# State-space convolution block with gated projection, normalisation and routed expert feed-forward

A Trainium2 kernel in raw Bass, and a series of changes to it. Each change is traced through the code, then its result is given.

The kernel projects the hidden states, runs a state-space convolution by Toeplitz matmuls and carried states, and gates the result. An eight-quad loop then transposes the gated tiles on the tensor engine, copies them out of PSUM, adds the centred residual projection, normalises each row, picks experts and scatters the rows to a DRAM table. A second loop takes 39 blocks of 128 dispatched rows through load, transpose, up matmul, ReLU, down matmul, residual and layer normalisation. The tensor, scalar, vector, sync and GPSIMD engines each run one in-order program. Named semaphores with cumulative counts order the engines' uses of the eight PSUM banks and the SBUF rings.

## The inputs

The reference program's inputs, by name, type and shape:

~~~text
L0_attn_hidden_states: float32 [8, 512, 128]
L0_attn_W_in: float32 [512, 128]
L0_attn_conv_w: float32 [256, 4]
L0_attn_conv_b: float32 [256]
L0_attn_log_dt: float32 [256]
L0_attn_log_A_real: float32 [256, 8]
L0_attn_A_imag: float32 [256, 8]
L0_attn_C_re: float32 [256, 8]
L0_attn_C_im: float32 [256, 8]
L0_attn_D: float32 [256]
L0_attn_W_out: float32 [128, 256]
L0_ffn_gate_w: float32 [8, 128]
L0_ffn_gate_b: float32 [8]
L0_ffn_expert_bias: float32 [8]
L0_ffn_w1: float32 [8, 128, 512]
L0_ffn_b1: float32 [8, 512]
L0_ffn_w2: float32 [8, 512, 128]
L0_ffn_b2: float32 [8, 128]
~~~

## The kernel

This version passes the check below. Parts that the changes do not touch are left out, as marked.

~~~python
import math
from contextlib import ExitStack
import numpy as np
import concourse.bass as bass
from concourse import mybir
F32 = mybir.dt.float32
I32 = mybir.dt.int32
U32 = mybir.dt.uint32
ALU = mybir.AluOpType
ACT = mybir.ActivationFunctionType
AX = mybir.AxisListType
P = 128
BATCH, SEQ, DM = 8, 512, 128
CHAN, STATES, TAPS = 256, 8, 4
EXPERTS, DFF = 8, 512
TOKENS = BATCH * SEQ
CHUNK = P
CHUNKS = SEQ // CHUNK
TILES = TOKENS // P
PAIRS = TILES // 2
GH = 8
STRIPS, STRIP = 4, 32
PAIR = GH // STRIPS
GROUPS = CHAN // GH
LAGS = CHUNKS - 1
SCOLS = LAGS * BATCH
KLEN = CHUNK + 1
KROW = 2 * CHUNK
BLOCKS = TILES + EXPERTS - 1
REGION = TOKENS + P
EMPTY_ROW = EXPERTS // 2 * REGION
SLOT_ROWS = EMPTY_ROW + P
FILL_ROWS = 7
FILL_TURNS = SLOT_ROWS // P // FILL_ROWS
FILLS = (5, 5, 5, 4)
KINDS = EXPERTS + 1
MANY = 1000.0
PHASES = ((4, 8), (6, 16))
assert all(blocks <= 4 * quads - (EXPERTS - 1) and blocks % 4 == 0 for quads, blocks in PHASES)
QUADS = TILES // 4
SHORT_PAUSE, PAUSED_STORES = 128, 24
ROW = DM + 4
TOKEN_COL = DM
NO_TOKEN = 1 << 17
MAGNITUDE = 0x7fffffff
FCH = DFF // P
EPS = 1e-5
MAGIC = float(1.5 * 2 ** 23)
TWO_PI = 6.2831850
QUARTER = float(math.pi / 2)
TURN = float(1.0 / (2.0 * math.pi))
T_SLOTS = 8
LAG_ORDER = (3, 1, 2)
X_BANKS, Z_BANKS = (4, 5, 0, 1), (2, 3, 6, 7)
LEAD = 3
WARMING = 3
A_BATCH = 4
XPAD = TAPS - 1
FIRST = 2 * GH
EARLY = 14
UP_BANKS, SLOT_BANKS, DOWN_BANKS = (0, 1, 4, 5), (2, 3), (6, 7)
AHEAD = 2
HT_LEAD, F1_LEAD = 3, 2
ROWS_RING, OUT_RING, STAGE_RING, DEEP = 12, 12, 4, 4
PAIRED = BLOCKS - 5
# ... lines 66 to 68 left out
def wait_past(engine, semaphore, count):
    if not isinstance(count, int) or count > 0:
        engine.wait_ge(semaphore, count)
def wait_apart(engine, semaphore, count):
    if not isinstance(count, int) or count > 0:
        engine.wait_ge(semaphore, count)
        engine.nop(nofuse=True)
def build(nc, hidden_t, w_in_t, conv_w, conv_b, states, d_skip, w_out, gate_w_t,
          gate_b, expert_bias, w1, b1, w2, b2, out):
    kext = nc.dram_tensor("kernel_rows", [CHAN, KROW], F32).ap()
    rows_dram = nc.dram_tensor("decay_and_turns", [2, P * GROUPS], F32).ap()
    toeplitz = bass.AP(kext.tensor, 0, [[1, P], [KROW, CHAN], [1, CHUNK]])
    slots_dram = nc.dram_tensor("dispatched_rows", [SLOT_ROWS, ROW], F32).ap()
    out_rows = out.rearrange("b l d -> (b l) d")
    ctx = ExitStack()
    with ctx:
        def sb(name, shape, dt=F32):
            return ctx.enter_context(nc.sbuf_tensor(name, shape, dt))
        def sem(name):
            return ctx.enter_context(nc.semaphore(name))
        banks = ctx.enter_context(nc.psum_tensor("banks", [P, 8 * 512], F32))
        bank = [banks[:, i * 512:(i + 1) * 512] for i in range(8)]
        def backwards(i, at, count):
            return bass.AP(banks[:, :].tensor, i * 512 + at, [[8 * 512, P], [CHUNK, count], [-1, CHUNK]])
        X = sb("X", [P, CHAN, TILES])
        Z = sb("Z", [P, CHAN, TILES])
        BR = sb("BR", [P, 3 * 4096])
        CR = sb("CR", [P, GROUPS * KLEN])
        TR = sb("TR", [P, T_SLOTS * GH * CHUNK])
        RE = sb("RE", [P, 4096 + 3840])
        RW, EN = RE[:, 0:4096], RE[:, 4096:]
# ... lines 100 to 108 left out
        XT = sb("XT", [P, A_BATCH, XPAD + SEQ])
# ... lines 110 to 112 left out
        BC = Wx[:, :, :].rearrange("p t c -> p (t c)").rearrange("p (k m c) -> p k m c", k=2, m=4)
        V = Win[:, 0:2 * GH * SCOLS].rearrange("p (k h c) -> p k h c", k=2, h=GH)
# ... lines 115 to 130 left out
        LATE = 2048 + 384
# ... lines 132 to 138 left out
        XG = EN[:, 2816:3328].rearrange("p (k h t) -> p k h t", k=2, h=GH)
        YT = EN[:, 3328:3840].rearrange("p (k c) -> p k c", k=2)
        GT = RW[:, 0:2048].rearrange("p (s k c) -> p s k c", s=2, k=4)
# ... lines 142 to 150 left out
        LG = EN[:, 3712:3744].rearrange("p (k e) -> p k e", k=4)
        first = EN[:, 3744:3776].rearrange("p (k e) -> p k e", k=4)
        top = EN[:, 3776:3784].rearrange("p (i k) -> p i k", i=2)
        def late(at, shape, dt=F32):
            view = CR[:, LATE + 768 + at:LATE + 768 + at + shape]
            return view if dt == F32 else view.bitcast(dt)
# ... lines 157 to 170 left out
        OH = EN[:, 0:80].rearrange("p (s e k) -> p s e k", s=2, e=EXPERTS)
# ... lines 172 to 182 left out
        XS = rows_home[:, 0:ROWS_RING * ROW].rearrange("p (s c) -> p s c", s=ROWS_RING)
        F = rows_home[:, 2048:2048 + OUT_RING * DM].rearrange("p (s c) -> p s c", s=OUT_RING)
        stage_home = Z[:, :, :].rearrange("p t c -> p (t c)")
        WS = stage_home[:, 0:STAGE_RING * DFF].rearrange("p (s c) -> p s c", s=STAGE_RING)
        HT = stage_home[:, 2048:2048 + DEEP * DFF].rearrange("p (s c) -> p s c", s=DEEP)
# ... lines 188 to 303 left out
        LOG_DT, LOG_A, A_IM, C_RE, C_IM = range(5)
        (DT, EA, AR, AI, TURNS, TH, EM1, ER, CM1, WR, WI, T1, T2, PP, QQ, AXX, AYY, MX, RAT, PHI, AMP, DEN, T3,
         T4) = range(24)
        def block_of(step, behind):
            n = step - behind
            return n if 0 <= n < BLOCKS else None
        def table_values(engine, which, n, last):
            return nc.values_load_multi_w_load_instructions(
                which[0:1, n:n + 4] if isinstance(n, int) else which[0:1, bass.ds(n, 4)], engines=[engine.engine], min_val=0, max_val=last,
                skip_runtime_bounds_check_because="the table is counted on the chip and clamped to its range")[1]
        def projected(slot, k):
            at = (k % 2) * (DM + EXPERTS)
            return bank[2 + slot * 2 + k // 2][:, at:at + DM + EXPERTS]
        def all_projected(slot, first_col, cols):
            pair = banks[:, (2 + slot * 2) * 512:(4 + slot * 2) * 512].rearrange("p (b c) -> p b c", b=2)
            return pair[:, :, 0:2 * (DM + EXPERTS)].rearrange("p b (k c) -> p b k c", k=2)[:, :, :, first_col:first_col + cols]
        def quad_of(step, behind):
            n = step - behind
            if not 0 <= n < QUADS:
                return None
            return n, n % 2, (n + A_BATCH) % BATCH
        def stage_weights(queue, n, e):
            wait_past(queue, s_up, n - (STAGE_RING - 1))
            queue.dma_start(WS[:, n % STAGE_RING, :], w1.rearrange("e d f -> (e d) f")[bass.ds(e * P, P), :])\
                 .then_inc(s_ws[n % STAGE_RING], 16)
        def load_batch(queue, b):
            slot = b % A_BATCH
            queue.dma_start(XT[:, slot, XPAD:], hidden_t[:, b, :]).then_inc(s_xt[slot], 16)
        block = ctx.enter_context(nc.Block(no_gpsimd_drain=True))
        @block.sync
        def _(sp):
# ... lines 335 to 355 left out
            for b in range(A_BATCH, BATCH):
                turns = FILLS[b - A_BATCH]
                sp.wait_ge(s_a, (b - A_BATCH) * 2 + 2)
                load_batch(sp, b)
                sp.dma_start(rows_of[:, filled:filled + turns, :],
# ... lines 361 to 366 left out
            def load_toeplitz(r, k):
                group = r * T_SLOTS + k
                if not isinstance(r, int):
                    sp.wait_ge(s_tm, group - (T_SLOTS - 1))
                sp.dma_start(Tring[:, k, :, :], toeplitz[:, bass.ds(group * GH, GH), :]).then_inc(s_t[k], 16)
# ... lines 372 to 379 left out
            sp.dma_start(B1, b1).then_inc(s_b1, 16)
            sp.dma_start(W2.rearrange("p e q -> p (e q)"), w2).then_inc(s_ew, 16)
            sp.dma_start(B2.rearrange("p e d -> p (e d)"), b2.to_broadcast([P, EXPERTS * DM])).then_inc(s_ew, 16)
            for n in range(QUADS - A_BATCH):
                sp.wait_ge(s_o, n * 4 + 4)
                load_batch(sp, n)
            last_row = EMPTY_ROW
            def load_slots(n, row):
                slot, turn = n % ROWS_RING, n // ROWS_RING
                if turn:
                    old = n - ROWS_RING
                    sp.wait_ge(s_out[old % OUT_RING], (old // OUT_RING + 1) * 16)
                sp.dma_start(XS[:, slot, :], slots_dram[bass.ds(row, P), :]).then_inc(s_xs[slot], 16)
            sp.wait_ge(s_be2, 1)
            experts = table_values(sp, bexp, 0, EXPERTS - 1)
            for n in range(STAGE_RING):
                stage_weights(sp, n, experts[n])
            sp.wait_ge(s_first, 1)
            rows = table_values(sp, first_row, 0, last_row)
            sp.wait_ge(s_tp, QUADS * 4)
            ends = [blocks for quads, blocks in PHASES]
            placed = [quads for quads, blocks in PHASES] + [QUADS]
            for n in range(placed[0]):
                sp.wait_ge(s_sc[(n + A_BATCH) % BATCH], 64)
            for n in range(4):
                load_slots(n, rows[n])
            for g in range(4, BLOCKS, 4):
                if g in ends:
                    phase = ends.index(g) + 1
                    sp.wait_ge(s_be2, phase + 1)
                    sp.wait_ge(s_first, phase + 1)
                    for n in range(placed[phase - 1], placed[phase]):
                        sp.wait_ge(s_sc[(n + A_BATCH) % BATCH], 64)
                rows = table_values(sp, first_row, g, last_row)
                experts = table_values(sp, bexp, g, EXPERTS - 1)
# ... lines 415 to 417 left out
            for k in range(OUT_RING):
                sp.wait_ge(s_out[k], 16 * ((BLOCKS - 1 - k) // OUT_RING + 1))
        @block.gpsimd
        def _(pool):
            nc.gpsimd.memset(XT[:, :, 0:XPAD], 0.0).then_inc(s_pad, 1)
            nc.gpsimd.iota(jrow[:, :], [[1, KLEN]], base=0, channel_multiplier=0, allow_small_or_imprecise_dtypes=True)
            nc.gpsimd.iota(tau[:, :], [[CHUNK, LAGS]], base=CHUNK - 1, channel_multiplier=-1,
# ... lines 425 to 459 left out
            def up_or_down(view, first_up, step_up, first_down, step_down):
                pairs = view.rearrange("p (q r) -> p r q", r=2)
                for r, at, step in ((0, first_up, step_up), (1, first_down, step_down)):
                    nc.gpsimd.iota(pairs[:, r, :], [[step, EXPERTS // 2]], base=at, channel_multiplier=0,
                                   allow_small_or_imprecise_dtypes=True)
# ... lines 465 to 485 left out
            def apart(columns):
                pauses[0] += 1
                nc.gpsimd.memset(pause[:, 0:columns], 0.0).then_inc(s_pause, 1)
                pool.wait_ge(s_pause, pauses[0])
            def quad_ready(n):
                wait_apart(pool, s_pos, n + 1)
                wait_apart(pool, s_x1, n + 1)
            def dispatch(n, k):
                batch = (n + A_BATCH) % BATCH
                pool.indirect_dma_start(slots_dram, bass.IndirectOffsetOnAxis(pos[:, batch, k:k + 1], 0),
                                        X1[:, batch, k, :], None).then_inc(s_sc[batch], 16)
# ... lines 497 to 534 left out
        def _(act):
# ... lines 536 to 545 left out
            def c_decay(groups):
                for g in groups:
                    last = nc.scalar.activation(Ctab[:, g, :], jrow[:, :], ACT.Exp, scale=sm[:, AR, g:g + 1])
                last.then_inc(s_ce, 1)
# ... lines 550 to 575 left out
            def state_decay(lag):
                nc.scalar.activation(decay[:, lag, :], decay_row, ACT.Exp, scale=tau[:, lag:lag + 1]).then_inc(s_be, 1)
            def c_sines(half):
                part = turnsC[:, half * 16:half * 16 + 16, :].rearrange("p g j -> p (g j)")
                act.wait_ge(s_ct, half + 1)
                nc.scalar.activation(part, part, ACT.Sin, scale=TWO_PI).then_inc(s_cs, 1)
            def c_turns(half):
                act.wait_ge(s_phi, 1)
                for g in range(half * 16, half * 16 + 16):
                    last = nc.scalar.activation(turnsC[:, g, :], jrow[:, :], ACT.Identity, scale=sm[:, TURNS, g:g + 1],
                                                bias=sm[:, PHI, g:g + 1])
                last.then_inc(s_cl, 1)
            keep_z(0, 0)
            act.wait_ge(s_rowl, 32)
# ... lines 590 to 615 left out
            nc.scalar.activation(ssq[:, 0, 0:1], epscol[:, :], ACT.Silu).then_inc(s_silu, 1)
            nc.scalar.activation(ssq[:, 1, 0:1], epscol[:, :], ACT.Copy).then_inc(s_cc, LEAD)
            keep_z(3, 2)
            def group_input(r, k):
                g = r * 2 + k
                wait_past(act, s_s, g - 1)
                nc.scalar.activation(XG[:, k, :, :], X[:, bass.ds(g * GH, GH), :], ACT.Silu).then_inc(s_xg, 1)
            def group_product(r, k):
                g = r * 2 + k
                wait_past(act, s_y, g)
                nc.scalar.activation(BC[:, k, LAGS, :], Ctab[:, bass.ds(g, 1), 1:KLEN].rearrange("p g j -> p (g j)"),
                                     ACT.Copy).then_inc(s_cc, 1)
                act.wait_ge(s_tm, g + 1)
                later_first = backwards(k, CHUNK - 1, 2)
                nc.scalar.activation(YT[:, k, :].rearrange("p (j u) -> p j u", j=2), later_first, ACT.Copy).then_inc(s_yt, 1)
            act.wait_ge(s_xfirst, 1)
            group_input(0, 0)
# ... lines 633 to 637 left out
            def gate_silu(r):
                part = Z[:, bass.ds(r * 2 * GH, 2 * GH), :].rearrange("p c t -> p (c t)")
                nc.scalar.activation(part, part, ACT.Silu).then_inc(s_zs, 1)
            def groups_and_gate(r):
                for k in range(2):
                    group_product(r, k)
                    group_input(r + 1, k)
                gate_silu(r + 1)
# ... lines 646 to 651 left out
            def copy_gated(s):
                at = quad_of(s, 0)
                if at:
                    n, slot, batch = at
                    wait_past(act, s_o, n * 4 - 4)
                    for j in range(2 if n else 1):
                        act.wait_ge(s_tp, n * 4 + (j * 2 + 2))
                        nc.scalar.activation(GT[:, slot, j * 2:j * 2 + 2, :].rearrange("p k c -> p (k c)"), bank[j],
                                             ACT.Copy).then_inc(s_gt, 1)
            def squares(s):
                at = quad_of(s, 1)
                if at:
                    n, slot, batch = at
                    wait_past(act, s_rs, n - 1)
                    for k in range(4):
                        act.wait_ge(s_o, n * 4 + (k // 2 * 2 + 2))
                        wait_past(act, s_sq, n * 4 + k)
                        nc.scalar.activation(square, projected(slot, k)[:, 0:DM], ACT.Square,
                                             accum_out=ssq[:, slot, k:k + 1]).then_inc(s_sq, 1)
            def deviation(s):
                at = quad_of(s, 1)
                if at:
                    n, slot, batch = at
                    act.wait_ge(s_sq, n * 4 + 4)
                    act.wait_ge(s_sqrt, 1)
                    nc.scalar.activation(sd[:, slot, :], ssq[:, slot, :], ACT.Sqrt, scale=1.0 / DM, bias=epscol[:, :])\
                      .then_inc(s_sd, 1)
            nc.scalar.activation(sd[:, 0, 0:1], epscol[:, :], ACT.Sqrt).then_inc(s_sqrt, 1)
            for s in range(QUADS + 1):
                if s != 1:
                    copy_gated(s)
                squares(s)
                deviation(s)
                if s == 1:
                    copy_gated(s)
            def copy_slots(t, j):
                n = t * DEEP + j
                act.wait_ge(s_ep, n + 1)
                wait_past(act, s_up, n - (DEEP - 1))
                nc.scalar.activation(XsT[:, j % DEEP, :], bank[SLOT_BANKS[j % 2]][:, 0:P], ACT.Copy).then_inc(s_ext, 1)
            def expert_deviations(t, j, part):
                act.wait_ge(s_f4, t * DEEP + (j + 1))
                nc.scalar.activation(esd[:, part], emv[:, part, 1], ACT.Sqrt, bias=epscol[:, :]).then_inc(s_f5, 1)
            def bias_and_relu(t, j, experts):
                n = t * DEEP + j
                act.wait_ge(s_up, n + 1)
                wait_past(act, s_dn, n - (DEEP - 1))
                for c in range(FCH):
                    last = nc.scalar.activation(HT[:, j, c * P:c * P + P], bank[UP_BANKS[j]][:, c * P:c * P + P],
                                                ACT.Relu, bias=B1[:, bass.ds(experts[j] * FCH + c, 1)])
                last.then_inc(s_ht, 1)
            def hidden_turn(t, deviations):
                experts = table_values(act, bexp, t * DEEP, EXPERTS - 1)
                for j in range(DEEP):
                    copy_slots(t, j + 1)
                    if j % 2 and deviations:
                        expert_deviations(t, j - DEEP, slice(j - 1, j + 1))
                    bias_and_relu(t, j, experts)
            act.wait_ge(s_be2, 1)
            nc.scalar.activation(HT[:, 0, 0:1], epscol[:, :], ACT.Copy).then_inc(s_ht, HT_LEAD)
            act.wait_ge(s_ht, HT_LEAD)
            act.wait_ge(s_b1, 16)
            copy_slots(0, 0)
            hidden_turn(0, False)
            hidden_turn(1, True)
            act.wait_ge(s_be2, 2)
            hidden_turn(2, True)
            hidden_turn(3, True)
            act.wait_ge(s_be2, 4)
            turns = BLOCKS // DEEP
            with act.Fori(4, turns) as t:
                hidden_turn(t, True)
            experts = table_values(act, bexp, turns * DEEP, EXPERTS - 1)
            copy_slots(turns, 1)
            bias_and_relu(turns, 0, experts)
# ... lines 727 to 735 left out
        def _(dve):
            steps = [0]
            def done(instruction):
                steps[0] += 1
                instruction.then_inc(s_vstep, 1)
                dve.wait_ge(s_vstep, steps[0])
# ... lines 742 to 763 left out
            def bias(i, k):
                n = i * 4 + k
                dve.wait_ge(s_a, n + 1)
                b = bass.ds(i * 2 + k // 2, 1)
                tt(x_pairs[:, :, k % 2, :, b].rearrange("p c j b -> p j (c b)"),
                   bank[X_BANKS[k]][:, :].rearrange("p (j c) -> p j c", j=2),
                   cbias[:, :].unsqueeze(1).to_broadcast([P, 2, CHAN]), ALU.add).then_inc(s_xb, 1)
            def state_turns(i, step):
                lag = tau[:, LAG_ORDER[i] - 1:LAG_ORDER[i]]
                for half in range(2):
# ... lines 774 to 778 left out
                    if step == 0:
                        ts(cosine.bitcast(I32), row, lag, None, ALU.mult).then_inc(s_bw, 1)
                    elif step == 1:
                        stt(sine, row, lag, cosine.bitcast(I32), ALU.mult, ALU.subtract).then_inc(s_bw, 1)
                    else:
                        ts(cosine.bitcast(U32), sine.bitcast(U32), MAGNITUDE, None, ALU.bitwise_and).then_inc(s_bt, 1)
            dve.wait_ge(s_cb, 16)
            dve.wait_ge(s_const, 1)
# ... lines 787 to 818 left out
            done(tt(v(T1), v(RAT), v(RAT), ALU.mult))
            ts(v(T3), v(T1), 1.0, None, ALU.add).then_inc(s_rat, 1)
            dve.wait_ge(s_rat, 1)
            done(tt(v(T1), v(EA), v(EA), ALU.mult))
# ... lines 823 to 829 left out
            def reflect(condition, about):
                done(ts(v(T2), v(PHI), -2.0, about, ALU.mult, ALU.add))
                done(tt(v(T2), v(T2), v(T1), ALU.mult))
                done(tt(v(PHI), v(PHI), v(T2), ALU.add))
# ... lines 834 to 847 left out
            def c_fraction(half):
                dve.wait_ge(s_cl, half + 1)
                wait_past(dve, s_ct, half)
                part, whole = turnsC[:, half * 16:half * 16 + 16, :], wholeC
                done(ts(whole, part, MAGIC, MAGIC, ALU.add, ALU.subtract))
                tt(part, part, whole, ALU.subtract).then_inc(s_ct, 1)
            def c_table(half):
                part = slice(half * 16, half * 16 + 16)
                dve.wait_ge(s_ce, 2)
                dve.wait_ge(s_cs, half + 1)
                tt(Ctab[:, part, :], Ctab[:, part, :], turnsC[:, part, :], ALU.mult).then_inc(s_c, 1)
# ... lines 859 to 934 left out
            def scale(s):
                at = quad_of(s, 1)
                if at:
                    n, slot, batch = at
                    dve.wait_ge(s_sd, n + 1)
                    nc.vector.reciprocal(rs[:, slot, :], sd[:, slot, :]).then_inc(s_rs, 1)
            def each_expert(a):
                return a.unsqueeze(2).to_broadcast([P, 4, EXPERTS])
            def hot(slot):
                return OH[:, slot, :, 0:4].rearrange("p e k -> p k e")
            def choose(s):
                at = quad_of(s, 1)
                if at:
                    n, slot, batch = at
                    dve.wait_ge(s_o, n * 4 + 4)
                    dve.wait_ge(s_rs, n + 1)
                    tt(LG.rearrange("p (b k) e -> p b k e", b=2), all_projected(slot, DM, EXPERTS),
# ... lines 952 to 968 left out
            def normalize_quad(s):
                at = quad_of(s, 1)
                if at:
                    n, slot, batch = at
                    tt(X1[:, batch, :, 0:DM].rearrange("p (b k) c -> p b k c", b=2), all_projected(slot, 0, DM),
                       rs[:, slot, :].rearrange("p (b k) -> p b k", b=2).unsqueeze(3).to_broadcast([P, 2, 2, DM]),
                       ALU.mult).then_inc(s_x1, 1)
            def places(s):
                at = quad_of(s, 2)
                if at:
                    n, slot, batch = at
                    dve.wait_ge(s_cp, n + 1)
                    wait_past(dve, s_pl, n * 4)
                    counted = bank[6 + slot][:, 0:40].rearrange("p (e k) -> p k e", e=EXPERTS)
                    tt(place, counted[:, 0:4, :], free_row.unsqueeze(1).to_broadcast([P, 4, EXPERTS]), ALU.add).then_inc(s_pl, 1)
                    dve.wait_ge(s_pl, n * 4 + 1)
                    tt(place, place, hot(slot), ALU.mult).then_inc(s_pl, 1)
                    tt(free_row, free_row, counted[:, 4, :], ALU.add).then_inc(s_pl, 1)
                    dve.wait_ge(s_pl, n * 4 + 3)
                    nc.vector.tensor_reduce(posf, place, AX.X, ALU.add).then_inc(s_pl, 1)
                    dve.wait_ge(s_pl, n * 4 + 4)
                    stt(pos[:, batch, :], posf, -1.0, posf, ALU.mult, ALU.max).then_inc(s_pos, 1)
            c = lambda i: cnt[:, i, :]
            blocks, taken = c(1)[:, 0:EXPERTS], c(5)[:, 0:EXPERTS]
            def kinds_of(at, end):
                count = end - at
                shape = [P, count, KINDS]
                return (count, lambda a: a.unsqueeze(1).to_broadcast(shape), brow[:, 0:count].unsqueeze(2).to_broadcast(shape),
                        passed[:, 0:count, :], begun[:, 0:count, :], block_rows[:, 0:count, :])
            def blocks_by_expert(quads, at):
                starts = [0] + [blocks_then for quads_then, blocks_then in PHASES]
                if at:
                    newly = c(0)[:, 0:EXPERTS] if at > starts[1] else taken
                    listed = at - starts[starts.index(at) - 1]
                    done(ts(newly, c(3)[:, 0:EXPERTS], -1.0, float(listed), ALU.mult, ALU.add))
                    done(stt(newly, newly, 0.0, blocks, ALU.max, ALU.min))
                    if at > starts[1]:
                        done(tt(taken, taken, newly, ALU.add))
                dve.wait_ge(s_pl, quads * 4)
                filled = free_row if at != PHASES[0][1] else free_then
                done(stt(blocks, filled, 1.0 / P, full_from[:, 1 if quads == QUADS else 0, :], ALU.mult, ALU.subtract))
                done(ts(blocks, blocks, MAGIC, MAGIC, ALU.add, ALU.subtract))
                if at:
                    done(tt(blocks, blocks, taken, ALU.subtract))
                done(nc.vector.tensor_tensor_scan(c(2), ones[:, 0:1].to_broadcast([P, KINDS]), c(1), 0.0, ALU.mult, ALU.add))
            def experts_of_blocks(at, end):
                count, each_kind, each_block, over, under, rows = kinds_of(at, end)
                tt(c(3), c(2), c(1), ALU.subtract)
                done(tt(over, each_kind(c(2)), each_block, ALU.is_le))
                tt(under, each_kind(c(3)), each_block, ALU.is_le)
                done(nc.vector.tensor_reduce(bexpf[:, 0:count], over, AX.X, ALU.add))
                ts(bexp[:, at:end], bexpf[:, 0:count], EXPERTS - 1.0, None, ALU.min).then_inc(s_be2, 2 if at == PHASES[-1][1] else 1)
                if at:
                    done(tt(c(4), c(3), c(5), ALU.subtract))
            def rows_of_kinds(at, end):
                count, each_kind, each_block, over, under, rows = kinds_of(at, end)
                tt(c(4), c(4) if at else c(3), back, ALU.mult)
                done(tt(under, under, over, ALU.subtract))
                done(tt(c(4), c(4), base, ALU.add))
            def rows_of_blocks(at, end):
                count, each_kind, each_block, over, under, rows = kinds_of(at, end)
                done(tt(rows, row_steps[:, 0:count, :], each_kind(c(4)), ALU.add))
                done(tt(rows, rows, under, ALU.mult))
                done(nc.vector.tensor_reduce(bstart[:, 0:count], rows, AX.X, ALU.add))
                nc.vector.tensor_copy(first_row[:, at:end], bstart[:, 0:count]).then_inc(s_first, 1)
                dve.wait_ge(s_first, 1 + sum(at >= blocks_then for quads_then, blocks_then in PHASES))
            dve.wait_ge(s_yc, GROUPS + LEAD)
            dve.wait_ge(s_cconst, 2)
# ... lines 1037 to 1042 left out
            dve.wait_ge(s_tp, 4)
            nc.vector.tensor_copy(GT[:, 0, 2:4, :].rearrange("p k c -> p (k c)"), bank[1]).then_inc(s_gt, 1)
            for s in range(QUADS + 2):
                if s != QUADS:
                    places(s)
                scale(s)
                choose(s)
                if s == QUADS:
                    places(s)
                normalize_quad(s)
                if s - 1 == PHASES[0][0]:
                    blocks_by_expert(PHASES[0][0], 0)
                    experts_of_blocks(0, PHASES[0][1])
                    rows_of_kinds(0, PHASES[0][1])
                    rows_of_blocks(0, PHASES[0][1])
                if s - 1 == PHASES[1][0]:
                    nc.vector.tensor_copy(free_then, free_row).then_inc(s_free, 1)
                    dve.wait_ge(s_free, 1)
            blocks_by_expert(PHASES[1][0], PHASES[0][1])
            experts_of_blocks(PHASES[0][1], PHASES[1][1])
            rows_of_kinds(PHASES[0][1], PHASES[1][1])
            rows_of_blocks(PHASES[0][1], PHASES[1][1])
            dve.wait_ge(s_ew, 32)
            dve.wait_ge(s_be2, 1)
            def second_bias(n, e):
                slot = n % OUT_RING
                dve.wait_ge(s_ep, n + 1)
                wait_past(dve, s_out[slot], n // OUT_RING * 16)
                tt(F[:, slot, :], XS[:, n % ROWS_RING, 0:DM], B2[:, bass.ds(e, 1), :].rearrange("p e d -> p (e d)"), ALU.add)\
                  .then_inc(s_f2, 1)
            def residual(n):
                slot = n % OUT_RING
                dve.wait_ge(s_dn, n + 1)
                dve.wait_ge(s_f2, n + 1)
                tt(F[:, slot, :], bank[DOWN_BANKS[n % 2]][:, 0:P], F[:, slot, :], ALU.add).then_inc(s_f1, 1)
            def deviations_then(n):
                return n // 2 + 1 if n < PAIRED else PAIRED // 2 + n - PAIRED + 1
            def scales_of(n):
                part = slice(n % DEEP, n % DEEP + (2 if n < PAIRED else 1))
                dve.wait_ge(s_f5, deviations_then(n))
                nc.vector.reciprocal(ers[:, part], esd[:, part]).then_inc(s_f6, 1)
            def normalize(n):
                slot, deep = n % OUT_RING, n % DEEP
                dve.wait_ge(s_f6, deviations_then(n))
                ts(F[:, slot, :], F[:, slot, :], emv[:, deep, 0:1], ers[:, deep:deep + 1], ALU.subtract, ALU.mult)\
                  .then_inc(s_f7, 1)
            def moments(n):
                slot, deep = n % OUT_RING, n % DEEP
                dve.wait_ge(s_f1, n + (F1_LEAD + 1))
                nc.vector.bn_stats(est[:, deep, :], F[:, slot, :]).then_inc(s_f3, 1)
            def mean_and_variance(n):
                deep = n % DEEP
                wait_apart(dve, s_f3, n + 1)
                nc.vector.bn_aggr(emv[:, deep, :], est[:, deep, :]).then_inc(s_f4, 1)
            experts = table_values(dve, bexp, 0, EXPERTS - 1)
            second_bias(0, experts[0])
            for new in range(BLOCKS):
# ... lines 1100 to 1107 left out
                    mean_and_variance(new)
                    normalize(new - 1)
                else:
                    mean_and_variance(new)
                if new == 0:
                    blocks_by_expert(QUADS, PHASES[1][1])
                elif new == 1:
                    experts_of_blocks(PHASES[1][1], BLOCKS + 1)
                elif new == 2:
                    rows_of_kinds(PHASES[1][1], BLOCKS + 1)
                elif new == 3:
                    rows_of_blocks(PHASES[1][1], BLOCKS + 1)
                if new + 1 < BLOCKS:
                    if new % 4 == 3:
                        if new + 1 == PHASES[0][1]:
                            dve.wait_ge(s_be2, 2)
                        elif new + 1 == PHASES[1][1]:
                            dve.wait_ge(s_be2, 4)
                        experts = table_values(dve, bexp, new + 1, EXPERTS - 1)
                    second_bias(new + 1, experts[(new + 1) % 4])
            scales_of(BLOCKS - 1)
            normalize(BLOCKS - 1)
        @block.tensor
        def _(pe):
            mm = nc.tensor.matmul
            def project_gates(k, j, slot):
                at = XPAD + (k % 2 * 2 + j) * CHUNK
                return mm(bank[Z_BANKS[k]][:, j * CHAN:(j + 1) * CHAN], XT[:, slot, at:at + CHUNK], Win[:, CHAN:],
                          start=True, stop=True)
            def project(i, k):
                n = i * 4 + k
                batch = i * 2 + k // 2
                slot = batch % A_BATCH
                pe.wait_ge(s_xt[slot], (batch // A_BATCH + 1) * 16)
                wait_past(pe, s_xb, n - 3)
                wait_past(pe, s_z, n - 3)
# ... lines 1144 to 1152 left out
                def project_z(j):
                    return project_gates(k, j, slot)
                if n < PAIRS - 1:
                    for j in range(2):
                        last = project_x(j)
                        if n >= 2:
                            last = project_z(j)
                    last.then_inc(s_a, 1)
                else:
                    project_x(0)
# ... lines 1163 to 1170 left out
            for j in range(2):
                mm(bank[6 + j][:, :], one_row[:, :], cw_row[:, j * 512:j * 512 + 512], start=True, stop=True).then_inc(s_cwb, 1)
            pe.wait_ge(s_win, 16)
            pe.wait_ge(s_xt[0], 16)
            for k in range(2):
                for j in range(2):
# ... lines 1177 to 1185 left out
            for q in range(4):
                for strip in range(4):
                    for half in range(2):
                        g = half * 16 + strip * 4 + q
                        last = mm(bank[half][strip * 32:strip * 32 + 32, 0:CHUNK], Sel[:, g, :], Ctab[:, g, 0:CHUNK],
                                  start=(q == 0), stop=(q == 3))
            last.then_inc(s_kp, 1)
            for i, k in steps[13:]:
                project(i, k)
            def sum_states(r, k):
# ... lines 1196 to 1202 left out
                for lag in range(LAGS):
                    cols = SCOLS - lag * BATCH
                    for strip in range(STRIPS):
                        at = slice(strip * STRIP, (strip + 1) * STRIP)
                        last = mm(out_s[at, :, lag * BATCH:], BC[:, k % 2, lag, at],
                                  xg[:, strip * PAIR:(strip + 1) * PAIR, 0:cols], start=(lag == 0), stop=(lag == LAGS - 1))
                last.then_inc(s_s, 1)
            def convolve(r, k):
                g = r * T_SLOTS + k
# ... lines 1212 to 1216 left out
                for h in range(GH):
                    at, part = h // 4 * P, h % 4 * TILES
                    last = mm(yt[part:part + TILES, at:at + P], xg[:, h, :], Tring[:, k, h, :], start=True, stop=True)
                last.then_inc(s_tm, 1)
            def finish(r, k):
                g, slot = r * T_SLOTS + k, k % 2
# ... lines 1223 to 1230 left out
                mm(y[:, 0:GH * TILES].rearrange("p (h t) -> p h t", h=GH)[:, :, BATCH:], BC[:, slot, LAGS, :],
                   V[:, slot, :, :], start=False, stop=True).then_inc(s_y, 1)
            pe.wait_ge(s_xb, PAIRS - 1)
            pe.wait_ge(s_z, PAIRS - 1)
# ... lines 1235 to 1243 left out
            pe.wait_ge(s_late, 64)
            mm(bank[2][:, 0:EXPERTS], centre[:, 0:DM], gwT[:, :], start=True, stop=True).then_inc(s_gwp, 1)
            finish(GROUPS // T_SLOTS - 1, T_SLOTS - 1)
            pe.wait_ge(s_gw, 1)
            pe.wait_ge(s_wo, 16)
            for j in range(2):
                last = mm(bank[3][:, j * (DM + EXPERTS):(j + 1) * (DM + EXPERTS)], w_out_d[:, j * P:j * P + P], centre[:, :],
                          start=True, stop=True)
            last.then_inc(s_wop, 1)
            pe.wait_ge(s_yc, GROUPS + LEAD)
            def transpose_gated(s):
                at = quad_of(s, 0)
                if at:
                    n, slot, batch = at
                    for k in range(4):
                        wait_past(pe, s_gt, n * 2 + (k // 2 - 1))
                        for j in range(2):
                            at = (k % 2) * 256 + j * P
                            last = nc.tensor.transpose(bank[k // 2][:, at:at + P], X[:, j * P:j * P + P, batch + k * BATCH],
                                                       ident[:, :])
                        last.then_inc(s_tp, 1)
            def output_projection(s):
                at = quad_of(s, 1)
                if at:
                    n, slot, batch = at
                    wait_past(pe, s_x1, n - 1)
                    wait_past(pe, s_sq, (n - 1) * 4)
                    pe.wait_ge(s_wox, 1)
                    pe.wait_ge(s_xt[batch % A_BATCH], 32 + 16 * (batch < A_BATCH))
                    for k in range(4):
                        pe.wait_ge(s_gt, n * 2 + (k // 2 + 1 if n else 2))
                        at = XPAD + k * CHUNK
                        mm(projected(slot, k), XT[:, batch % A_BATCH, at:at + CHUNK], centre[:, :], start=True, stop=False)
                        for j in range(2):
                            last = mm(projected(slot, k), GT[:, slot, k, j * P:j * P + P], Wo[:, j, :], start=False,
                                      stop=(j == 1))
                        last.then_inc(s_o, 1)
            def count(s):
                at = quad_of(s, 2)
                if at:
                    n, slot, batch = at
                    pe.wait_ge(s_oh, n + 1)
                    pe.wait_ge(s_oc, 2)
                    wait_past(pe, s_pl, (n - 1) * 4)
                    counted = bank[6 + slot][:, 0:40]
                    mm(counted, before[:, :], OH[:, slot, :, :].rearrange("p e k -> p (e k)"), start=True, stop=False)
                    pe.wait_ge(s_upto, n + 1)
                    mm(counted, ones[:, :], upto[:, slot, :], start=False, stop=True).then_inc(s_cp, 1)
            pe.wait_ge(s_cconst, 2)
            for s in range(QUADS + 1):
                if s != 1:
                    transpose_gated(s)
                if s == 2:
                    count(s)
                output_projection(s)
                if s == 1:
                    transpose_gated(s)
                if s != 2:
                    count(s)
            def transpose_slots(r, m):
                n, slot = r * ROWS_RING + m, m % ROWS_RING
                pe.wait_ge(s_xs[slot], (r + (m // ROWS_RING + 1)) * 16)
                wait_past(pe, s_ext, n - 1)
                nc.tensor.transpose(bank[SLOT_BANKS[m % 2]][:, 0:P], XS[:, slot, 0:DM], ident[:, :]).then_inc(s_ep, 1)
            def up(r, m):
                n, stage = r * ROWS_RING + m, m % STAGE_RING
                pe.wait_ge(s_ws[stage], (r * (ROWS_RING // STAGE_RING) + (m // STAGE_RING + 1)) * 16)
                pe.wait_ge(s_ext, n + 1)
                wait_past(pe, s_ht, n + (HT_LEAD - 3))
                for c in range(FCH):
                    last = mm(bank[UP_BANKS[m % 4]][:, c * P:c * P + P], WS[:, stage, c * P:c * P + P], XsT[:, m % DEEP, :],
                              start=True, stop=True)
                last.then_inc(s_up, 1)
            def down(r, m, experts):
                n = r * ROWS_RING + m
                pe.wait_ge(s_ht, n + (HT_LEAD + 1))
                pe.wait_ge(s_f1, n + (F1_LEAD - 1))
                e = bass.ds(experts[m % 4], 1)
                for c in range(FCH):
                    last = mm(bank[DOWN_BANKS[m % 2]][:, 0:P], HT[:, m % DEEP, c * P:c * P + P],
                              W2[:, e, c * DM:(c + 1) * DM].rearrange("p e d -> p (e d)"),
                              start=(c == 0), stop=(c == FCH - 1))
                last.then_inc(s_dn, 1)
            pe.wait_ge(s_sq, (QUADS - 1) * 4)
            pe.wait_ge(s_x1, QUADS - 1)
            transpose_slots(0, 0)
            transpose_slots(0, 1)
            up(0, 0)
            count(QUADS + 1)
            pe.wait_ge(s_ew, 32)
            pe.wait_ge(s_be2, 1)
            pe.wait_ge(s_sq, QUADS * 4)
            pe.wait_ge(s_x1, QUADS)
            transpose_slots(0, 2)
            up(0, 1)
            pe.wait_ge(s_pl, QUADS * 4)
            with pe.Fori(0, BLOCKS // ROWS_RING) as r:
                pe.wait_ge(s_be2, r + 1)
                for m in range(ROWS_RING):
                    if m == 4:
                        pe.wait_ge(s_be2, r + 2)
                    transpose_slots(r, m + 3)
                    up(r, m + 2)
                    if m % 4 == 0:
                        experts = table_values(pe, bexp, r * ROWS_RING + m, EXPERTS - 1)
                    down(r, m, experts)
            tail = BLOCKS // ROWS_RING
            up(tail, 2)
            experts = table_values(pe, bexp, BLOCKS - 3, EXPERTS - 1)
            for m in range(3):
                down(tail, m, experts)
_ORDER = ("hidden_t", "w_in_t", "conv_w", "conv_b", "states", "d_skip",
          "w_out", "gate_w_t", "gate_b", "expert_bias", "w1", "b1", "w2", "b2")
def kernel(**inputs):
    import numpy as _np
    import concourse.bacc as _bacc
# ... lines 1360 to 1362 left out
    def by_group(x):
        return x.reshape((GH, GROUPS) + x.shape[1:]).swapaxes(0, 1).reshape(x.shape)
    def by_state(x):
        x = x.reshape(STRIPS, PAIR, GROUPS, STATES).transpose(0, 1, 3, 2).reshape(STRIPS, 1, PAIR * STATES, GROUPS)
        return _np.concatenate([x, x], axis=1).reshape(P, GROUPS)
# ... lines 1368 to 1389 left out
    for name in _ORDER:
        x = _np.ascontiguousarray(laid[name])
        arrays[name] = x
        args.append(nc.dram_tensor(name, x.shape, _mybir.dt.from_np(x.dtype), kind="ExternalInput").ap())
    args.append(nc.dram_tensor("out", (BATCH, SEQ, DM), F32, kind="ExternalOutput").ap())
# ... lines 1395 to 1398 left out
~~~

## The check

Each version is built for the chip and then run in the instruction-level simulator with its race detector on. The run must end, and the outputs must be finite and agree with the reference within bounds. A version can fail by a data race (a PSUM bank conflict among them), a semaphore race, a deadlock, NaN or inf, wrong values, a read of memory that it has not written, or a refusal by the build. The simulator fills memory that was never written with NaN and refuses most reads of bytes that still belong to an earlier tile.

## Change 1, to the kernel above

~~~diff
--- before.py
+++ after.py
@@ -1264,7 +1264,24 @@
                         last.then_inc(s_tp, 1)
             def output_projection(s):
                 at = quad_of(s, 1)
-                if at:
+                if at and at[0] < 2:
+                    n, slot, batch = at
+                    pe.wait_ge(s_wox, 1)
+                    pe.wait_ge(s_xt[batch % A_BATCH], 32 + 16 * (batch < A_BATCH))
+                    def unchanged(k):
+                        at = XPAD + k * CHUNK
+                        mm(projected(slot, k), XT[:, batch % A_BATCH, at:at + CHUNK], centre[:, :], start=True, stop=False)
+                    unchanged(0)
+                    unchanged(2)
+                    for k in range(4):
+                        if k % 2:
+                            unchanged(k)
+                        pe.wait_ge(s_gt, n * 2 + (k // 2 + 1 if n else 2))
+                        for j in range(2):
+                            last = mm(projected(slot, k), GT[:, slot, k, j * P:j * P + P], Wo[:, j, :], start=False,
+                                      stop=(j == 1))
+                        last.then_inc(s_o, 1)
+                elif at:
                     n, slot, batch = at
                     wait_past(pe, s_x1, n - 1)
                     wait_past(pe, s_sq, (n - 1) * 4)
~~~

For the first two quads, `output_projection` issues the `centre` matmuls of `k` 0 and 2 before it waits on `s_gt`, and those of `k` 1 and 3 just before their `GT` matmuls. Two things are to be checked: whether each `start=True` matmul finds no other accumulation group open in its bank, and whether the banks written ahead of the `s_gt` wait have no reader left.

`projected(slot, k)` lies in bank `2 + slot * 2 + k // 2`, so `k` 0 and 1 share one bank and `k` 2 and 3 the next. `unchanged(0)` and `unchanged(2)` open groups in different banks: 2 and 3 for quad 0, 4 and 5 for quad 1. `unchanged(1)` is issued behind the stopping `GT` matmul of `k` 0, and `unchanged(3)` behind that of `k` 2. The Trainium skill's "PSUM — Partial Sum Buffer" says a group's first matmul clears the written-bits of its whole bank but leaves the data. The neighbouring sum is already complete, so it keeps its value.

Quad 1 follows `transpose_gated(2)`, which has awaited `s_gt` 4, the largest count quad 1 asks for. Quad 0 writes bank 2 behind `pe.wait_ge(s_gw, 1)` and bank 3 behind `pe.wait_ge(s_wox, 1)`, the waits ahead of its reads of `centre[:, :]` and `Wo`; the lines that copy out the products that `s_gwp` and `s_wop` report from those banks are left out. `pe.wait_ge(s_yc, GROUPS + LEAD)` also stands ahead.

The dropped `s_x1` and `s_sq` waits had counts of 0 or less, for which `wait_past` emits nothing.

Verdict: it passes the check.

Result: the version passed the check.

## Change 2, on top of change 1

~~~diff
--- before.py
+++ after.py
@@ -317,6 +317,7 @@
         def all_projected(slot, first_col, cols):
             pair = banks[:, (2 + slot * 2) * 512:(4 + slot * 2) * 512].rearrange("p (b c) -> p b c", b=2)
             return pair[:, :, 0:2 * (DM + EXPERTS)].rearrange("p b (k c) -> p b k c", k=2)[:, :, :, first_col:first_col + cols]
+        first_turned = bank[UP_BANKS[1]][:, 0:P]
         def quad_of(step, behind):
             n = step - behind
             if not 0 <= n < QUADS:
@@ -678,17 +679,19 @@
                       .then_inc(s_sd, 1)
             nc.scalar.activation(sd[:, 0, 0:1], epscol[:, :], ACT.Sqrt).then_inc(s_sqrt, 1)
             for s in range(QUADS + 1):
-                if s != 1:
+                if s not in (1, 2):
                     copy_gated(s)
                 squares(s)
                 deviation(s)
-                if s == 1:
+                if s in (1, 2):
                     copy_gated(s)
-            def copy_slots(t, j):
+            def copy_slots(t, j, turned=None):
                 n = t * DEEP + j
+                if turned is None:
+                    turned = bank[SLOT_BANKS[j % 2]][:, 0:P]
                 act.wait_ge(s_ep, n + 1)
                 wait_past(act, s_up, n - (DEEP - 1))
-                nc.scalar.activation(XsT[:, j % DEEP, :], bank[SLOT_BANKS[j % 2]][:, 0:P], ACT.Copy).then_inc(s_ext, 1)
+                nc.scalar.activation(XsT[:, j % DEEP, :], turned, ACT.Copy).then_inc(s_ext, 1)
             def expert_deviations(t, j, part):
                 act.wait_ge(s_f4, t * DEEP + (j + 1))
                 nc.scalar.activation(esd[:, part], emv[:, part, 1], ACT.Sqrt, bias=epscol[:, :]).then_inc(s_f5, 1)
@@ -703,7 +706,8 @@
             def hidden_turn(t, deviations):
                 experts = table_values(act, bexp, t * DEEP, EXPERTS - 1)
                 for j in range(DEEP):
-                    copy_slots(t, j + 1)
+                    if deviations or j:
+                        copy_slots(t, j + 1)
                     if j % 2 and deviations:
                         expert_deviations(t, j - DEEP, slice(j - 1, j + 1))
                     bias_and_relu(t, j, experts)
@@ -711,7 +715,8 @@
             nc.scalar.activation(HT[:, 0, 0:1], epscol[:, :], ACT.Copy).then_inc(s_ht, HT_LEAD)
             act.wait_ge(s_ht, HT_LEAD)
             act.wait_ge(s_b1, 16)
-            copy_slots(0, 0)
+            copy_slots(0, 0, first_turned)
+            copy_slots(0, 1, first_turned)
             hidden_turn(0, False)
             hidden_turn(1, True)
             act.wait_ge(s_be2, 2)
@@ -1053,6 +1058,7 @@
                 if s - 1 == PHASES[0][0]:
                     blocks_by_expert(PHASES[0][0], 0)
                     experts_of_blocks(0, PHASES[0][1])
+                if s - 2 == PHASES[0][0]:
                     rows_of_kinds(0, PHASES[0][1])
                     rows_of_blocks(0, PHASES[0][1])
                 if s - 1 == PHASES[1][0]:
@@ -1117,7 +1123,7 @@
                     rows_of_kinds(PHASES[1][1], BLOCKS + 1)
                 elif new == 3:
                     rows_of_blocks(PHASES[1][1], BLOCKS + 1)
-                if new + 1 < BLOCKS:
+                if new + 1 < PAIRED - 1:
                     if new % 4 == 3:
                         if new + 1 == PHASES[0][1]:
                             dve.wait_ge(s_be2, 2)
@@ -1125,6 +1131,15 @@
                             dve.wait_ge(s_be2, 4)
                         experts = table_values(dve, bexp, new + 1, EXPERTS - 1)
                     second_bias(new + 1, experts[(new + 1) % 4])
+                elif new <= PAIRED:
+                    early = 2 * new - PAIRED + 3
+                    if early % 4 == 3:
+                        second_bias(early, experts[3])
+                        experts = table_values(dve, bexp, early + 1, EXPERTS - 1)
+                        second_bias(early + 1, experts[0])
+                    else:
+                        for n in (early, early + 1):
+                            second_bias(n, experts[n % 4])
             scales_of(BLOCKS - 1)
             normalize(BLOCKS - 1)
         @block.tensor
@@ -1308,15 +1323,12 @@
                     mm(counted, ones[:, :], upto[:, slot, :], start=False, stop=True).then_inc(s_cp, 1)
             pe.wait_ge(s_cconst, 2)
             for s in range(QUADS + 1):
-                if s != 1:
+                if s not in (1, 2):
                     transpose_gated(s)
-                if s == 2:
-                    count(s)
                 output_projection(s)
-                if s == 1:
+                if s in (1, 2):
                     transpose_gated(s)
-                if s != 2:
-                    count(s)
+                count(s)
             def transpose_slots(r, m):
                 n, slot = r * ROWS_RING + m, m % ROWS_RING
                 pe.wait_ge(s_xs[slot], (r + (m // ROWS_RING + 1)) * 16)
@@ -1349,18 +1361,20 @@
             count(QUADS + 1)
             pe.wait_ge(s_ew, 32)
             pe.wait_ge(s_be2, 1)
-            pe.wait_ge(s_sq, QUADS * 4)
-            pe.wait_ge(s_x1, QUADS)
             transpose_slots(0, 2)
             up(0, 1)
-            pe.wait_ge(s_pl, QUADS * 4)
             with pe.Fori(0, BLOCKS // ROWS_RING) as r:
                 pe.wait_ge(s_be2, r + 1)
                 for m in range(ROWS_RING):
                     if m == 4:
                         pe.wait_ge(s_be2, r + 2)
                     transpose_slots(r, m + 3)
+                    if m == 0:
+                        pe.wait_ge(s_sq, QUADS * 4)
+                        pe.wait_ge(s_x1, QUADS)
                     up(r, m + 2)
+                    if m == 0:
+                        pe.wait_ge(s_pl, QUADS * 4)
                     if m % 4 == 0:
                         experts = table_values(pe, bexp, r * ROWS_RING + m, EXPERTS - 1)
                     down(r, m, experts)
~~~

The change has `copy_slots` read blocks 0 and 1 from `first_turned`, reorders step 2, delays the first block rows and late tensor-engine waits, and pairs the last `second_bias` calls. Two things are to be checked: whether `transpose_slots` writes blocks 0 and 1 where `copy_slots` reads them, and whether the `s_sq` and `s_x1` waits still precede every write to the last quad's banks.

`transpose_slots` still writes `bank[SLOT_BANKS[m % 2]][:, 0:P]`: block 0 goes to bank 2 and block 1 to bank 3. `copy_slots(0, 0, first_turned)` and `copy_slots(0, 1, first_turned)` read `bank[UP_BANKS[1]][:, 0:P]`, which is bank 1. Those 128 columns were last written by `transpose_gated(7)` with `k` 2 and `j` 0, from `X` for batch 3. The next writer of bank 1, `up(0, 1)`, awaits `s_ext` 2, so both copies see the old gated tile. Counts 1 and 2 of `s_ep` report only the transposes in banks 2 and 3. `XsT` slots 0 and 1 therefore receive the same gated data, and neither receives its block.

Quad 7 has slot 1 and uses banks 4 and 5. Ahead of the `s_sq` and `s_x1` waits the block transposes write banks 2 and 3, and `up(0, 0)` and `up(0, 1)` write banks 0 and 1. The first write to bank 4 is `up(0, 2)`, behind both waits, so that place holds.

The reads are ordered and finite, but the feed-forward of blocks 0 and 1 works on gated activations, and those output rows are wrong.

Verdict: it gives wrong values.

Result: the version gave wrong values.

~~~text
output 0 (8, 512, 128): relative error 5.829e-02 (under 2e-2 is asked for); farthest at (6, 31, 33): -1.3861347436904907 for -0.21258503198623657
~~~

## Change 3, on top of change 1

~~~diff
--- before.py
+++ after.py
@@ -678,11 +678,11 @@
                       .then_inc(s_sd, 1)
             nc.scalar.activation(sd[:, 0, 0:1], epscol[:, :], ACT.Sqrt).then_inc(s_sqrt, 1)
             for s in range(QUADS + 1):
-                if s != 1:
+                if s not in (1, 2):
                     copy_gated(s)
                 squares(s)
                 deviation(s)
-                if s == 1:
+                if s in (1, 2):
                     copy_gated(s)
             def copy_slots(t, j):
                 n = t * DEEP + j
@@ -1308,15 +1308,12 @@
                     mm(counted, ones[:, :], upto[:, slot, :], start=False, stop=True).then_inc(s_cp, 1)
             pe.wait_ge(s_cconst, 2)
             for s in range(QUADS + 1):
-                if s != 1:
+                if s not in (1, 2):
                     transpose_gated(s)
-                if s == 2:
-                    count(s)
                 output_projection(s)
-                if s == 1:
+                if s in (1, 2):
                     transpose_gated(s)
-                if s != 2:
-                    count(s)
+                count(s)
             def transpose_slots(r, m):
                 n, slot = r * ROWS_RING + m, m % ROWS_RING
                 pe.wait_ge(s_xs[slot], (r + (m // ROWS_RING + 1)) * 16)
@@ -1349,18 +1346,20 @@
             count(QUADS + 1)
             pe.wait_ge(s_ew, 32)
             pe.wait_ge(s_be2, 1)
-            pe.wait_ge(s_sq, QUADS * 4)
-            pe.wait_ge(s_x1, QUADS)
             transpose_slots(0, 2)
             up(0, 1)
-            pe.wait_ge(s_pl, QUADS * 4)
             with pe.Fori(0, BLOCKS // ROWS_RING) as r:
                 pe.wait_ge(s_be2, r + 1)
                 for m in range(ROWS_RING):
                     if m == 4:
                         pe.wait_ge(s_be2, r + 2)
                     transpose_slots(r, m + 3)
+                    if m == 0:
+                        pe.wait_ge(s_sq, QUADS * 4)
+                        pe.wait_ge(s_x1, QUADS)
                     up(r, m + 2)
+                    if m == 0:
+                        pe.wait_ge(s_pl, QUADS * 4)
                     if m % 4 == 0:
                         experts = table_values(pe, bexp, r * ROWS_RING + m, EXPERTS - 1)
                     down(r, m, experts)
~~~

In step 2 the gated transposes and copies and `count` move behind the projection and squares, and the final `s_sq`, `s_x1` and `s_pl` waits move into the block loop. Two things are to be checked: whether nothing awaited ahead of `count(2)` depends on its `s_cp`, and whether no matmul or transpose ahead of the moved waits writes a bank they protect.

Step 2 on the tensor engine is now `output_projection(2)` for quad 1, `transpose_gated(2)`, then `count(2)` for quad 0. The first two await `s_gt` 3 and 4. Quad 0's two copies and the two of `copy_gated(1)` make four. `copy_gated(1)` ends the scalar engine's step 1 and awaits `s_tp` 6 and 8 from `transpose_gated(1)`. The vector engine stands at `places(2)` for `s_cp` 1, but none of these counts comes from its step 2. In the scalar engine's step 2, `squares(2)` passes 0 to the `s_rs` wait. `count(2)` is reached with its own waits unaltered. Quad 1's early `centre` matmuls now write banks 4 and 5 behind `s_gt` 2, which quad 0 awaited: one copy from the scalar and one from the vector engine, each behind that engine's earlier reads.

Quad 7 uses banks 4 and 5. Ahead of the moved `s_sq` and `s_x1` waits, the block transposes write banks 2 and 3, which the kept counts 28 and 7 release from quad 6. `up(0, 0)` and `up(0, 1)` write banks 0 and 1 behind `s_ext` 1 and 2, which the scalar engine raises after `copy_gated(7)`. Bank 4 is first written by `up(0, 2)`, behind both waits. Bank 6 is first reused by `down(0, 0)`, behind `s_pl` 32.

Verdict: it passes the check.

Result: the version passed the check.

## Change 4, on top of change 3

~~~diff
--- before.py
+++ after.py
@@ -317,6 +317,8 @@
         def all_projected(slot, first_col, cols):
             pair = banks[:, (2 + slot * 2) * 512:(4 + slot * 2) * 512].rearrange("p (b c) -> p b c", b=2)
             return pair[:, :, 0:2 * (DM + EXPERTS)].rearrange("p b (k c) -> p b k c", k=2)[:, :, :, first_col:first_col + cols]
+        def first_turned(n):
+            return bank[UP_BANKS[1]][:, n * P:n * P + P]
         def quad_of(step, behind):
             n = step - behind
             if not 0 <= n < QUADS:
@@ -684,11 +686,13 @@
                 deviation(s)
                 if s in (1, 2):
                     copy_gated(s)
-            def copy_slots(t, j):
+            def copy_slots(t, j, turned=None):
                 n = t * DEEP + j
+                if turned is None:
+                    turned = bank[SLOT_BANKS[j % 2]][:, 0:P]
                 act.wait_ge(s_ep, n + 1)
                 wait_past(act, s_up, n - (DEEP - 1))
-                nc.scalar.activation(XsT[:, j % DEEP, :], bank[SLOT_BANKS[j % 2]][:, 0:P], ACT.Copy).then_inc(s_ext, 1)
+                nc.scalar.activation(XsT[:, j % DEEP, :], turned, ACT.Copy).then_inc(s_ext, 1)
             def expert_deviations(t, j, part):
                 act.wait_ge(s_f4, t * DEEP + (j + 1))
                 nc.scalar.activation(esd[:, part], emv[:, part, 1], ACT.Sqrt, bias=epscol[:, :]).then_inc(s_f5, 1)
@@ -703,7 +707,8 @@
             def hidden_turn(t, deviations):
                 experts = table_values(act, bexp, t * DEEP, EXPERTS - 1)
                 for j in range(DEEP):
-                    copy_slots(t, j + 1)
+                    if deviations or j:
+                        copy_slots(t, j + 1)
                     if j % 2 and deviations:
                         expert_deviations(t, j - DEEP, slice(j - 1, j + 1))
                     bias_and_relu(t, j, experts)
@@ -711,7 +716,8 @@
             nc.scalar.activation(HT[:, 0, 0:1], epscol[:, :], ACT.Copy).then_inc(s_ht, HT_LEAD)
             act.wait_ge(s_ht, HT_LEAD)
             act.wait_ge(s_b1, 16)
-            copy_slots(0, 0)
+            copy_slots(0, 0, first_turned(0))
+            copy_slots(0, 1, first_turned(1))
             hidden_turn(0, False)
             hidden_turn(1, True)
             act.wait_ge(s_be2, 2)
@@ -1053,6 +1059,7 @@
                 if s - 1 == PHASES[0][0]:
                     blocks_by_expert(PHASES[0][0], 0)
                     experts_of_blocks(0, PHASES[0][1])
+                if s - 2 == PHASES[0][0]:
                     rows_of_kinds(0, PHASES[0][1])
                     rows_of_blocks(0, PHASES[0][1])
                 if s - 1 == PHASES[1][0]:
@@ -1117,7 +1124,7 @@
                     rows_of_kinds(PHASES[1][1], BLOCKS + 1)
                 elif new == 3:
                     rows_of_blocks(PHASES[1][1], BLOCKS + 1)
-                if new + 1 < BLOCKS:
+                if new + 1 < PAIRED - 1:
                     if new % 4 == 3:
                         if new + 1 == PHASES[0][1]:
                             dve.wait_ge(s_be2, 2)
@@ -1125,6 +1132,15 @@
                             dve.wait_ge(s_be2, 4)
                         experts = table_values(dve, bexp, new + 1, EXPERTS - 1)
                     second_bias(new + 1, experts[(new + 1) % 4])
+                elif new <= PAIRED:
+                    early = 2 * new - PAIRED + 3
+                    if early % 4 == 3:
+                        second_bias(early, experts[3])
+                        experts = table_values(dve, bexp, early + 1, EXPERTS - 1)
+                        second_bias(early + 1, experts[0])
+                    else:
+                        for n in (early, early + 1):
+                            second_bias(n, experts[n % 4])
             scales_of(BLOCKS - 1)
             normalize(BLOCKS - 1)
         @block.tensor
@@ -1313,12 +1329,14 @@
                 output_projection(s)
                 if s in (1, 2):
                     transpose_gated(s)
-                count(s)
-            def transpose_slots(r, m):
+                if s != QUADS:
+                    count(s)
+            def transpose_slots(r, m, into=None):
                 n, slot = r * ROWS_RING + m, m % ROWS_RING
+                turned = bank[SLOT_BANKS[m % 2]][:, 0:P] if into is None else into
                 pe.wait_ge(s_xs[slot], (r + (m // ROWS_RING + 1)) * 16)
                 wait_past(pe, s_ext, n - 1)
-                nc.tensor.transpose(bank[SLOT_BANKS[m % 2]][:, 0:P], XS[:, slot, 0:DM], ident[:, :]).then_inc(s_ep, 1)
+                nc.tensor.transpose(turned, XS[:, slot, 0:DM], ident[:, :]).then_inc(s_ep, 1)
             def up(r, m):
                 n, stage = r * ROWS_RING + m, m % STAGE_RING
                 pe.wait_ge(s_ws[stage], (r * (ROWS_RING // STAGE_RING) + (m // STAGE_RING + 1)) * 16)
@@ -1338,16 +1356,18 @@
                               W2[:, e, c * DM:(c + 1) * DM].rearrange("p e d -> p (e d)"),
                               start=(c == 0), stop=(c == FCH - 1))
                 last.then_inc(s_dn, 1)
+            pe.wait_ge(s_gt, QUADS * 2)
+            for m in range(2):
+                transpose_slots(0, m, first_turned(m))
+            up(0, 0)
+            count(QUADS)
+            pe.wait_ge(s_ew, 32)
+            pe.wait_ge(s_be2, 1)
             pe.wait_ge(s_sq, (QUADS - 1) * 4)
             pe.wait_ge(s_x1, QUADS - 1)
-            transpose_slots(0, 0)
-            transpose_slots(0, 1)
-            up(0, 0)
-            count(QUADS + 1)
-            pe.wait_ge(s_ew, 32)
-            pe.wait_ge(s_be2, 1)
             transpose_slots(0, 2)
             up(0, 1)
+            count(QUADS + 1)
             with pe.Fori(0, BLOCKS // ROWS_RING) as r:
                 pe.wait_ge(s_be2, r + 1)
                 for m in range(ROWS_RING):
~~~

Blocks 0 and 1 are transposed into two column ranges of one up bank, the last two `count` calls move later, and row tables and late `second_bias` calls are rescheduled. Two things are to be checked: whether `transpose_slots(0, 1)` cannot write that bank while `copy_slots(0, 0)` reads it, and whether the moved `count` calls leave no cycle of waits through `s_cp`.

`first_turned(0)` and `first_turned(1)` are columns 0 to 127 and 128 to 255 of bank 1, in all 128 partitions. `transpose_slots(0, 0, ...)` raises `s_ep` to 1, which releases `copy_slots(0, 0, first_turned(0))` on the scalar engine. The tensor engine's next instruction is `transpose_slots(0, 1, ...)`. It awaits `s_xs[1]` 16, a load; its `wait_past(pe, s_ext, n - 1)` has count 0 and emits nothing. `up(0, 0)`, which awaits `s_ext` 1, comes only behind that second transpose. So the scalar engine reads bank 1 while the tensor engine writes it, with nothing between them. The Trainium skill's "PSUM — Partial Sum Buffer" states that two engines collide in one bank and quadrant even at disjoint columns, so the chip is harmed too.

The moved counts are sound. Ahead of `count(QUADS)` the row load needs `s_first` 1 and the scalar engine needs `s_rs` 6, both from vector step 6, which has used `s_cp` 5. `count(QUADS + 1)` asks for `s_pl` 24, from `places(7)` after `s_cp` 6, which `count(7)` gives inside the loop.

The version fails at bank 1, on the second block's transpose.

Verdict: it fails with a data race.

Result: the version failed with a data race.

~~~text
PsumBankConflict: PSUM bank conflict (core 0): PE WRITE(banks) and the earlier Activation READ(banks) both use PSUM bank 1, partitions 0-31, and nothing orders them: the earlier instruction is Activation instruction #274 and engine PE is only synchronized with Activation instructions through #262. Two engines may not access one 2048-byte PSUM bank within the same 32-partition quadrant at the same time, reads included and whether or not their bytes overlap (here partitions 0-127 on Activation and 0-127 on PE): the bank is one single-ported RAM per partition and the hardware does not arbitrate. On trn2 the NEFF runs to completion and NRT reports TRAINIUM_NC_ERROR_TYPE_PSUM_COLLISION (NRT_EXEC_COMPLETED_WITH_ERR, code 1004), a colliding read can return corrupted data and a colliding Activation or DVE write is mostly dropped; measured for every pairing of a PE write, an Activation read or write and a DVE read or write in one block, clean across quadrants and across banks. Order the two with a semaphore wait, or put them on different banks. (neuron-cc's scheduler fences such pairs, in a pass concourse does not run; Tile serializes the accesses to each PSUM bank.)
[cut]
~~~

## Change 5, on top of change 3

~~~diff
--- before.py
+++ after.py
@@ -317,6 +317,7 @@
         def all_projected(slot, first_col, cols):
             pair = banks[:, (2 + slot * 2) * 512:(4 + slot * 2) * 512].rearrange("p (b c) -> p b c", b=2)
             return pair[:, :, 0:2 * (DM + EXPERTS)].rearrange("p b (k c) -> p b k c", k=2)[:, :, :, first_col:first_col + cols]
+        first_turned = bank[UP_BANKS[1]][:, 0:P]
         def quad_of(step, behind):
             n = step - behind
             if not 0 <= n < QUADS:
@@ -684,11 +685,13 @@
                 deviation(s)
                 if s in (1, 2):
                     copy_gated(s)
-            def copy_slots(t, j):
+            def copy_slots(t, j, turned=None):
                 n = t * DEEP + j
+                if turned is None:
+                    turned = bank[SLOT_BANKS[j % 2]][:, 0:P]
                 act.wait_ge(s_ep, n + 1)
                 wait_past(act, s_up, n - (DEEP - 1))
-                nc.scalar.activation(XsT[:, j % DEEP, :], bank[SLOT_BANKS[j % 2]][:, 0:P], ACT.Copy).then_inc(s_ext, 1)
+                nc.scalar.activation(XsT[:, j % DEEP, :], turned, ACT.Copy).then_inc(s_ext, 1)
             def expert_deviations(t, j, part):
                 act.wait_ge(s_f4, t * DEEP + (j + 1))
                 nc.scalar.activation(esd[:, part], emv[:, part, 1], ACT.Sqrt, bias=epscol[:, :]).then_inc(s_f5, 1)
@@ -703,7 +706,8 @@
             def hidden_turn(t, deviations):
                 experts = table_values(act, bexp, t * DEEP, EXPERTS - 1)
                 for j in range(DEEP):
-                    copy_slots(t, j + 1)
+                    if deviations or j:
+                        copy_slots(t, j + 1)
                     if j % 2 and deviations:
                         expert_deviations(t, j - DEEP, slice(j - 1, j + 1))
                     bias_and_relu(t, j, experts)
@@ -1053,6 +1057,7 @@
                 if s - 1 == PHASES[0][0]:
                     blocks_by_expert(PHASES[0][0], 0)
                     experts_of_blocks(0, PHASES[0][1])
+                if s - 2 == PHASES[0][0]:
                     rows_of_kinds(0, PHASES[0][1])
                     rows_of_blocks(0, PHASES[0][1])
                 if s - 1 == PHASES[1][0]:
@@ -1117,7 +1122,7 @@
                     rows_of_kinds(PHASES[1][1], BLOCKS + 1)
                 elif new == 3:
                     rows_of_blocks(PHASES[1][1], BLOCKS + 1)
-                if new + 1 < BLOCKS:
+                if new + 1 < PAIRED - 1:
                     if new % 4 == 3:
                         if new + 1 == PHASES[0][1]:
                             dve.wait_ge(s_be2, 2)
@@ -1125,6 +1130,15 @@
                             dve.wait_ge(s_be2, 4)
                         experts = table_values(dve, bexp, new + 1, EXPERTS - 1)
                     second_bias(new + 1, experts[(new + 1) % 4])
+                elif new <= PAIRED:
+                    early = 2 * new - PAIRED + 3
+                    if early % 4 == 3:
+                        second_bias(early, experts[3])
+                        experts = table_values(dve, bexp, early + 1, EXPERTS - 1)
+                        second_bias(early + 1, experts[0])
+                    else:
+                        for n in (early, early + 1):
+                            second_bias(n, experts[n % 4])
             scales_of(BLOCKS - 1)
             normalize(BLOCKS - 1)
         @block.tensor
@@ -1313,12 +1327,14 @@
                 output_projection(s)
                 if s in (1, 2):
                     transpose_gated(s)
-                count(s)
-            def transpose_slots(r, m):
+                if s != QUADS:
+                    count(s)
+            def transpose_slots(r, m, into=None):
                 n, slot = r * ROWS_RING + m, m % ROWS_RING
+                turned = bank[SLOT_BANKS[m % 2]][:, 0:P] if into is None else into
                 pe.wait_ge(s_xs[slot], (r + (m // ROWS_RING + 1)) * 16)
                 wait_past(pe, s_ext, n - 1)
-                nc.tensor.transpose(bank[SLOT_BANKS[m % 2]][:, 0:P], XS[:, slot, 0:DM], ident[:, :]).then_inc(s_ep, 1)
+                nc.tensor.transpose(turned, XS[:, slot, 0:DM], ident[:, :]).then_inc(s_ep, 1)
             def up(r, m):
                 n, stage = r * ROWS_RING + m, m % STAGE_RING
                 pe.wait_ge(s_ws[stage], (r * (ROWS_RING // STAGE_RING) + (m // STAGE_RING + 1)) * 16)
@@ -1338,16 +1354,18 @@
                               W2[:, e, c * DM:(c + 1) * DM].rearrange("p e d -> p (e d)"),
                               start=(c == 0), stop=(c == FCH - 1))
                 last.then_inc(s_dn, 1)
+            pe.wait_ge(s_gt, QUADS * 2)
+            transpose_slots(0, 0, first_turned)
+            up(0, 0)
+            transpose_slots(0, 1, first_turned)
+            count(QUADS)
+            pe.wait_ge(s_ew, 32)
+            pe.wait_ge(s_be2, 1)
             pe.wait_ge(s_sq, (QUADS - 1) * 4)
             pe.wait_ge(s_x1, QUADS - 1)
-            transpose_slots(0, 0)
-            transpose_slots(0, 1)
-            up(0, 0)
-            count(QUADS + 1)
-            pe.wait_ge(s_ew, 32)
-            pe.wait_ge(s_be2, 1)
             transpose_slots(0, 2)
             up(0, 1)
+            count(QUADS + 1)
             with pe.Fori(0, BLOCKS // ROWS_RING) as r:
                 pe.wait_ge(s_be2, r + 1)
                 for m in range(ROWS_RING):
~~~

Blocks 0 and 1 are transposed in turn into `first_turned`, `hidden_turn(0, False)` skips its first `copy_slots`, and `count` calls, row tables and late `second_bias` calls are rescheduled. Two things are to be checked: whether `transpose_slots(0, 1)` overwrites `first_turned` only after block 0 is copied, and whether the scalar engine copies both blocks from `first_turned` and raises `s_ext` for each.

`transpose_slots(0, 0, first_turned)` writes bank 1, and `up(0, 0)` follows with `pe.wait_ge(s_ext, n + 1)`, a count of 1. `transpose_slots(0, 1, first_turned)` is issued behind it, so it cannot write before the scalar engine's first slot copy has finished. That order holds, whatever the copy reads.

The call `copy_slots(0, 0)` passes no `turned`, so it reads `bank[SLOT_BANKS[0]]`, bank 2, where quad 6 (slot 0) was projected. Its `s_ep` 1 now comes from a transpose ahead of `pe.wait_ge(s_x1, QUADS - 1)`. The tensor engine has by then awaited `s_x1` only to 6, in `output_projection(8)`. The scalar engine's `s_rs` 6 and the row load's `s_first` 1 reach no further than vector step 6. `normalize_quad(7)` reads banks 2 and 3 for quad 6 in step 7, so two engines read bank 2 unordered. The Trainium skill's "PSUM — Partial Sum Buffer" counts two reads as a collision as well.

A second fault comes later: `hidden_turn(0, False)` skips `copy_slots(0, 1)`, so block 1 is never copied and `s_ext` falls one short. The collision at block 0 precedes that turn.

Verdict: it fails with a data race.

Result: the version failed with a data race.

~~~text
PsumBankConflict: PSUM bank conflict (core 0): Activation READ(banks) and the earlier DVE READ(banks) both use PSUM bank 2, partitions 0-31, and nothing orders them: the earlier instruction is DVE instruction #292 and engine Activation is only synchronized with DVE instructions through #277. Two engines may not access one 2048-byte PSUM bank within the same 32-partition quadrant at the same time, reads included and whether or not their bytes overlap (here partitions 0-127 on DVE and 0-127 on Activation): the bank is one single-ported RAM per partition and the hardware does not arbitrate. On trn2 the NEFF runs to completion and NRT reports TRAINIUM_NC_ERROR_TYPE_PSUM_COLLISION (NRT_EXEC_COMPLETED_WITH_ERR, code 1004), a colliding read can return corrupted data and a colliding Activation or DVE write is mostly dropped; measured for every pairing of a PE write, an Activation read or write and a DVE read or write in one block, clean across quadrants and across banks. Order the two with a semaphore wait, or put them on different banks. (neuron-cc's scheduler fences such pairs, in a pass concourse does not run; Tile serializes the accesses to each PSUM bank.)
[cut]
~~~
